# A change to a kernel

A Trainium2 kernel in Tile for eight cores. Each change is traced through the code before it is run; then its result is given, and at the end why.

## The inputs

From the reference program:

~~~python
kernel_name = 'mk_macaron_d1_jaxref_r8_591c04'
~~~

The reference program's inputs, by name, type and shape, before any split over the cores:

~~~text
L0_attn_x: bfloat16 [4, 512, 128]
L0_attn_Wa: bfloat16 [128, 16]
L0_attn_ba: bfloat16 [16]
L0_attn_We: bfloat16 [128, 16]
L0_attn_be: bfloat16 [16]
L0_attn_Wi: bfloat16 [128, 128]
L0_attn_Wo: bfloat16 [128, 128]
L0_attn_Wv: bfloat16 [128, 128]
L0_attn_Wout: bfloat16 [128, 128]
L0_attn_chi: bfloat16 [16]
L0_attn_beta_p: bfloat16 [16]
L0_attn_iv_p: bfloat16 [16]
L0_attn_ov_p: bfloat16 [16]
L0_ffn_gate_w: bfloat16 [128, 8]
L0_ffn_Wg: bfloat16 [8, 128, 256]
L0_ffn_Wu: bfloat16 [8, 128, 256]
L0_ffn_Wd: bfloat16 [8, 256, 128]
~~~

## The kernel

This version passes the check below. Lines that stand in the diff are not repeated here, as marked.

~~~python
# ... lines 1 to 3 stand in the diff
from concourse import mybir
from concourse.libnrt import (
    PhysicalAddress,
    get_dma_mask_from_physical,
    logical_to_physical_core_id,
    TRN2_NUM_CORES_PER_NODE as NODE,
)
BF = mybir.dt.bfloat16
F16 = mybir.dt.float16
F32 = mybir.dt.float32
# ... lines 14 to 24 stand in the diff
    c32[:, :128] = np.eye(128)
    for r in range(N_ROUNDS):
        step = float(FAN) ** -(r + 1)
        c32[:, 128 + r] = -(p % 16 + 1) * step
        c32[p, 136 + 8 * r + p // 16] = step
    c16 = np.zeros((128, 4, 128), np.float16)
    c16[:, 0] = np.eye(128)
    c16[:, 1] = (p[:, None] // 16 == p[None, :] // 16)
    for g in range(4):
        c16[p, 3, 16 * g + 4 * g + p // 32] = 1.0
    for j in p:
        c16[j, 2, j ^ 4] = -1.0 if j % 8 < 4 else 1.0
    return c32, c16
def kernel(tc, ins, outs):
    nc = tc.nc
    out = outs[0]
    V, S, T, G = nc.vector, nc.scalar, nc.tensor, nc.gpsimd
    ET = mybir.EngineType
    def route(arm, rank):
        node = arm.logical - arm.logical % 8
        pd = logical_to_physical_core_id((node + rank) % NODE, arm.node_id_4, trn_type="TRN2")
        pa = PhysicalAddress.from_phys(pd, node_id=arm.node_id_4)
        return pa, get_dma_mask_from_physical(arm.pa.phys, pd)
    def peer_send(cc, dst, src, sem):
        n = None
        for arm in tc.SwitchCoreId([ET.Pool], n=4 * NODE):
            pa, mask = route(arm, arm.logical % 8 ^ 1)
            k = bin(mask).count("1")
            assert n in (None, k)
            n = k
            cc.remote_dma(dst, src, remote_sem=sem, pid=pa.pnc, routing_id=pa.rid, dma_engine_mask=mask)
        cc.wait_inc(sem, n, acquire=[dst])
# ... lines 57 to 62 stand in the diff
        tc.sbuf_pool(name="rot", bufs=3) as rp,
        tc.psum_pool(name="psA", bufs=2) as pA,
        tc.psum_pool(name="psB", bufs=1) as pB,
        tc.psum_pool(name="psM", bufs=2) as pM,
# ... lines 67 to 90 stand in the diff
        nc.sync.dma_start(out=wqk[:, 1], in_=ins["L0_attn_Wo"][:, :])
        wv = cp.tile([128, 160], BF, name="wv")
        nc.sync.dma_start(out=wv[:, 0:128], in_=ins["L0_attn_Wv"][:, :])
        nc.sync.dma_start(out=wv[:, 128:144], in_=ins["L0_attn_We"][:, :])
        nc.sync.dma_start(out=wv[:, 144:160], in_=ins["L0_attn_Wa"][:, :])
        wo = cp.tile([128, 128], BF, name="wo")
        nc.sync.dma_start(out=wo[:], in_=ins["L0_attn_Wout"][:, :])
        brow = cp.tile([1, 160], BF, name="brow")
# ... lines 99 to 110 stand in the diff
        gw = cp.tile([128, 8], F32, name="gw")
        onesrow = cp.tile([1, 128], BF, name="onesrow")
        G.memset(onesrow[:], 1.0)
        eps = cp.tile([128, 1], F32, name="eps")
        G.memset(eps[:], 1e-5)
        wqkz = cp.tile([128, 2, 16, 32], BF, name="wqkz")
        G.memset(wqkz[:], 0.0)
# ... lines 118 to 200 stand in the diff
                cnt = wp.tile([128, N_ROUNDS], F32, name="cnt" + nm)
                ind = wp.tile([128, N_ROUNDS], F32, name="ind" + nm)
                ind16 = wp.tile([128, N_ROUNDS], F16, name="ind16" + nm)
                junk = wp.tile([128, 512], BF, name="junk" + nm)
# ... lines 205 to 214 stand in the diff
                tb = pM.tile([128, 512], F32, name="m", tag="m")
                def update(r):
                    last = r + 1 == N_ROUNDS
                    if not last:
                        V.tensor_scalar(out=ind16[:, r : r + 1], in0=cnt[:, r : r + 1], scalar1=-257.0, scalar2=None, op0=ALU.is_ge)
                        jp = pM.tile([128, 512], F32, name="m", tag="m")
                        T.matmul(jp[:, 0:1], lhsT=blk, rhs=ind16[:, r : r + 1], start=True, stop=True)
                    V.tensor_scalar(out=ind[:, r : r + 1], in0=cnt[:, r : r + 1], scalar1=-257.0, scalar2=None, op0=ALU.is_ge)
                    T.matmul(tb[:, 0:8], lhsT=ind[:, r : r + 1].to_broadcast([128, 128]),
                             rhs=c32[:, 136 + 8 * r : 144 + 8 * r], start=(r == 0), stop=last)
                    if not last:
                        step = -(float(FAN) ** -(r + 1))
                        V.scalar_tensor_tensor(out=thr[:, r + 1 : r + 2], in0=jp[:, 0:1], scalar=step,
                                               in1=bas[:, r : r + 1], op0=ALU.mult, op1=ALU.add)
                        V.scalar_tensor_tensor(out=lo[:, r + 1 : r + 2], in0=jp[:, 0:1], scalar=step,
                                               in1=lo[:, r : r + 1], op0=ALU.mult, op1=ALU.add)
                        if r + 2 < N_ROUNDS:
                            V.tensor_tensor(out=bas[:, r + 1 : r + 2], in0=lo[:, r + 1 : r + 2], in1=njv(r + 2), op=ALU.add)
# ... lines 233 to 328 stand in the diff
                pv = ps[:, 0 : 2 * n].rearrange("p (t n) -> p t n", n=n)
                for t in range(2):
                    T.matmul(pv[:, t], lhsT=src[:, t * 128 : (t + 1) * 128], rhs=wv[:, 0:n], start=True, stop=False)
                    T.matmul(pv[:, t], lhsT=onesrow[:], rhs=brow[:, 0:n], start=False, stop=True)
                ez = wp.tile([128, 2, n - 128], F32, name=f"ez{i}")
                S.activation(out=ez[:], in_=pv[:, :, 128:n], func=AF.Exp, scale=-1.0)
                V.tensor_scalar(out=ez[:], in0=ez[:], scalar1=1.0, scalar2=None, op0=ALU.add)
                ex = wp.tile([128, 2, 16], F32, name=f"ex{i}")
                V.reciprocal(ex[:], ez[:, :, 0:16])
                for t in range(2):
                    V.tensor_tensor(out=va[i][:, t, :, 0:8],
                                    in0=pv[:, t, 0:128].rearrange("p (h d) -> p h d", d=8),
                                    in1=ex[:, t].unsqueeze(2).to_broadcast([128, 16, 8]), op=ALU.mult)
# ... lines 342 to 349 stand in the diff
            def scores(u):
                i, pr = units[u]
                sps[u] = sp = pA.tile([128, 2, 2, 256], F32, name="a", tag="a")
                for kt in range(2):
                    for z in range(2):
                        hd = 2 * pr + z
                        g, r = hd // 4, hd % 4
                        rows = slice(32 * r, 32 * r + 32)
                        T.matmul(sp[:, z, kt], lhsT=kT[i][rows, g, kt * 128 : (kt + 1) * 128], rhs=qT[rows, g],
                                 start=True, stop=True, tile_position=(32 * r, 0))
            def attend(u):
                i, pr = units[u]
                pe = rp.tile([128, 2, 2, 256], BF, name="pe")
                S.activation(out=pe[:], in_=sps[u][:], func=AF.Exp, scale=float(1.0 / np.sqrt(8.0)))
                return pe
            def weigh(u, pe):
                i, pr = units[u]
                for z in range(2):
                    hd = 2 * pr + z
                    for kt in range(2):
                        for qt in range(2):
                            T.matmul(av[:, qt, hd, 0:10], lhsT=pe[:, z, kt, qt * 128 : (qt + 1) * 128],
                                     rhs=va[i][:, kt, hd], start=(u == 0 and z == kt == qt == 0), stop=True,
                                     skip_group_check=True)
            sq = wp.tile([128, 3, 4, 256], F16, name="sq")
            nm = wp.tile([16, 3], F32, name="nm")
            bad = wp.tile([16, 1], F32, name="bad")
            badi = wp.tile([1, 1], mybir.dt.int32, name="badi")
            def norms(k, src):
                V.tensor_tensor(out=sq[:, k], in0=src[:], in1=src[:], op=ALU.mult)
                ps = pM.tile([128, 512], F32, name="m", tag="m")
                for g in range(4):
                    T.matmul(ps[0:16, 0:256], lhsT=c16[:, 3, 16 * g : 16 * g + 16], rhs=sq[:, k, g],
                             start=(g == 0), stop=(g == 3))
                V.tensor_reduce(out=nm[:, k : k + 1], in_=ps[0:16, 0:256], op=ALU.max, axis=AX)
            def range_flag():
                V.tensor_tensor(out=nm[:, 1:2], in0=nm[:, 1:2], in1=nm[:, 2:3], op=ALU.max)
                V.tensor_tensor(out=nm[:, 0:1], in0=nm[:, 0:1], in1=nm[:, 1:2], op=ALU.mult)
# ... lines 388 to 394 stand in the diff
                sc = float(1.0 / np.sqrt(8.0))
                for hd in range(16):
                    g, r = hd // 4, hd % 4
                    rows = slice(32 * r, 32 * r + 32)
                    for qt in range(2):
                        sp = pA.tile([128, 2, 256], F32, name="s2", tag="a")
                        for i in range(2):
                            T.matmul(sp[:, i], lhsT=qT[rows, g, qt * 128 : (qt + 1) * 128], rhs=kT[i][rows, g],
                                     start=True, stop=True, tile_position=(32 * r, 0))
                        mx = rp.tile([128, 1], F32, name="mx")
                        V.tensor_reduce(out=mx[:], in_=sp[:], op=ALU.max, axis=mybir.AxisListType.XY, negate=True)
                        V.tensor_scalar(out=mx[:], in0=mx[:], scalar1=sc, scalar2=None, op0=ALU.mult)
                        pq = rp.tile([128, 2, 256], F16, name="pq")
                        S.activation(out=pq[:], in_=sp[:], func=AF.Exp, scale=sc, bias=mx[:])
                        tp = pM.tile([128, 4, 128], F16, name="m2", tag="m")
                        for k in range(4):
                            T.transpose(tp[:, k], pq[:, k // 2, (k % 2) * 128 : (k % 2) * 128 + 128], id16)
                        pk = rp.tile([128, 4, 128], F16, name="pk")
                        V.tensor_copy(pk[:], tp[:])
# ... lines 414 to 443 stand in the diff
            dn = wp.tile([128, 2, 16], F32, name="dn")
            V.tensor_tensor(out=dn[:], in0=apr[:], in1=av[:, :, :, 9], op=ALU.mult)
            V.tensor_tensor(out=dn[:], in0=dn[:], in1=av[:, :, :, 8], op=ALU.add)
            V.reciprocal(dn[:], dn[:])
            o = wp.tile([128, 2, 16, 8], F16, name="o")
            oTp = pM.tile([128, 256], F16, name="m2", tag="m")
            oT = wp.tile([128, 256], F16, name="oT")
            ao = pM.tile([128, 512], F32, name="m", tag="m")
            x2 = wp.tile([128, 2, 128], F32, name="x2")
            for t in range(2):
                V.tensor_tensor(out=o[:, t], in0=av[:, t, :, 0:8], in1=dn[:, t].unsqueeze(2).to_broadcast([128, 16, 8]),
                                op=ALU.mult)
                T.transpose(oTp[:, t * 128 : (t + 1) * 128], o[:, t].rearrange("p h d -> p (h d)"), id16)
            V.tensor_copy(oT[:], oTp[:])
# ... lines 458 to 464 stand in the diff
                                       op0=ALU.mult, op1=ALU.add)
            n_eng = 8
            for arm in tc.SwitchCoreId([ET.Pool], n=4 * NODE):
                me = arm.logical % 8
                if me == 0:
                    G.tensor_copy(gath[:, 0], xf[:])
                    cc.wait_inc(cc.sems[3], 7 * n_eng, acquire=[gath[:]])
                else:
                    pa, mask = route(arm, 0)
                    eng = [i for i in range(16) if mask >> i & 1][:n_eng]
                    assert len(eng) == n_eng
                    cc.remote_dma(gath[:, me], xf[:], remote_sem=cc.sems[3], pid=pa.pnc, routing_id=pa.rid,
                                  dma_engine_mask=sum(1 << i for i in eng))
        for q, eng in ((0, nc.sync), (1, nc.scalar)):
            eng.dma_start(
                out=out[2 * q : 2 * q + 2].rearrange("b (h p c) d -> p (b h) (c d)", h=2, c=2),
                in_=gath[:, 4 * q : 4 * q + 4],
            )
~~~

## The check

Each version is built for the chip and then run in the instruction-level simulator with its race detector on. The run must end, and the outputs must be finite and agree with the reference within bounds. A version can fail by a data race, a semaphore race, a deadlock, NaN or inf, wrong values, a read of memory that it has not written, or a refusal by the build. The simulator fills memory that was never written with NaN and refuses most reads of bytes that still belong to an earlier tile. Tile gives a tile its slot at its first write; tiles of one tag take their slots in the order in which the code first writes them, while other ready work may be reordered; a deadlock over slots is found when the kernel is built.

## Change 1, to the kernel above

~~~diff
--- before.py
+++ after.py
@@ -1,3 +1,4 @@
+import ml_dtypes
 import numpy as np
 import concourse.bass as bass
 import concourse.tile as tile
@@ -14,11 +15,12 @@
 ALU = mybir.AluOpType
 AF = mybir.ActivationFunctionType
 AX = mybir.AxisListType.X
+BF_NP = ml_dtypes.bfloat16
 N_ROUNDS = 5
 FAN = 17
 SAFE = 64.0
 def input_shard_spec():
-    return {"L0_attn_x": (("core_a", "core_b"), "hbm", None)}
+    return {"L0_attn_x": (("core_a", "core_b"), None, None)}
 def _consts():
     p = np.arange(128)
     c32 = np.zeros((128, 128 + 8 + 8 * N_ROUNDS), np.float32)
@@ -57,6 +59,7 @@
     c32_np, c16_np = _consts()
     c32_d = nc.inline_tensor(c32_np, name="c32")
     c16_d = nc.inline_tensor(c16_np, name="c16")
+    idb_d = nc.inline_tensor(np.eye(128).astype(BF_NP), name="idb")
     with (
         tc.sbuf_pool(name="const", bufs=1) as cp,
         tc.sbuf_pool(name="work", bufs=1) as wp,
@@ -67,24 +70,35 @@
     ):
         wrm = cp.tile([128, 512], BF, name="wrm")
         V.memset(wrm[:], 0.0)
-        S.preload_act_table_set("natural_log_exp_and_others")
-        xb = cp.tile([128, 2, 128], BF, name="xb")
-        nc.sync.dma_start(out=xb[:], in_=ins["L0_attn_x"][0].rearrange("(p c) d -> p c d", c=2))
+        xb = cp.tile([128, 4, 128], BF, name="xb")
+        for arm in tc.SwitchCoreId([ET.SP], n=4 * NODE):
+            for k in range(2):
+                hf = arm.logical % 2 ^ k
+                nc.sync.dma_start(
+                    out=xb[:, 2 * k : 2 * k + 2],
+                    in_=ins["L0_attn_x"][0, 256 * hf : 256 * hf + 256].rearrange("(p c) d -> p c d", c=2))
+        idb = cp.tile([128, 128], BF, name="idb")
+        nc.scalar.dma_start(out=idb[:], in_=idb_d[:, :])
+        gwb = cp.tile([128, 8], BF, name="gwb")
+        nc.scalar.dma_start(out=gwb[:], in_=ins["L0_ffn_gate_w"][:, :])
         c32 = cp.tile([128, 136 + 8 * N_ROUNDS], F32, name="c32s")
         nc.scalar.dma_start(out=c32[:], in_=c32_d[:, :])
-        gwb = cp.tile([128, 8], BF, name="gwb")
-        nc.sync.dma_start(out=gwb[:], in_=ins["L0_ffn_gate_w"][:, :])
+        c16 = cp.tile([128, 4, 128], F16, name="c16s")
+        nc.scalar.dma_start(out=c16[:], in_=c16_d[:, :, :])
+        S.preload_act_table_set("natural_log_exp_and_others")
         wg = cp.tile([128, 8, 256], BF, name="wg")
         wu = cp.tile([128, 8, 256], BF, name="wu")
         wd = cp.tile([128, 8, 2, 128], BF, name="wd")
-        c16 = cp.tile([128, 4, 128], F16, name="c16s")
         def load_experts(q):
             es = slice(4 * q, 4 * q + 4)
             nc.sync.dma_start(out=wg[:, es], in_=ins["L0_ffn_Wg"][es].rearrange("e d i -> d e i"))
             nc.sync.dma_start(out=wu[:, es], in_=ins["L0_ffn_Wu"][es].rearrange("e d i -> d e i"))
             nc.sync.dma_start(out=wd[:, es], in_=ins["L0_ffn_Wd"][es].rearrange("e (p h) d -> p e h d", h=2))
         load_experts(0)
-        nc.sync.dma_start(out=c16[:], in_=c16_d[:, :, :])
+        prm = cp.tile([128, 4], BF, name="prm")
+        for i, nm in enumerate(["L0_attn_beta_p", "L0_attn_iv_p", "L0_attn_ov_p", "L0_attn_chi"]):
+            src = ins[nm][:].unsqueeze(1).unsqueeze(2).to_broadcast([16, 8, 1])
+            nc.sync.dma_start(out=prm[:, i : i + 1], in_=src)
         load_experts(1)
         wqk = cp.tile([128, 2, 128], BF, name="wqk")
         nc.sync.dma_start(out=wqk[:, 0], in_=ins["L0_attn_Wi"][:, :])
@@ -99,12 +113,8 @@
         G.memset(brow[:], 0.0)
         nc.sync.dma_start(out=brow[:, 128:144], in_=ins["L0_attn_be"][:].unsqueeze(0))
         nc.sync.dma_start(out=brow[:, 144:160], in_=ins["L0_attn_ba"][:].unsqueeze(0))
-        prm = cp.tile([128, 4], BF, name="prm")
-        for i, nm in enumerate(["L0_attn_beta_p", "L0_attn_iv_p", "L0_attn_ov_p", "L0_attn_chi"]):
-            src = ins[nm][:].unsqueeze(1).unsqueeze(2).to_broadcast([16, 8, 1])
-            nc.sync.dma_start(out=prm[:, i : i + 1], in_=src)
         id32 = c32[:, 0:128]
-        ones32 = cp.tile([16, 1], F32, name="ones32")
+        ones32 = cp.tile([128, 128], F32, name="ones32")
         G.memset(ones32[:], 1.0)
         id16 = c16[:, 0]
         blk = c16[:, 1]
@@ -118,83 +128,119 @@
         va = [wp.tile([128, 2, 16, 10], F16, name=f"va{i}") for i in range(2)]
         for i in range(2):
             G.memset(va[i][:, :, :, 9:10], 1.0)
-        affo = [wp.tile([128, 2, 8], F32, name=f"affo{i}") for i in range(2)]
+        affo = wp.tile([128, 2, 8], F32, name="affo")
         xTo = wp.tile([128, 256], F16, name="xTo")
         gath = wp.tile([128, 8, 256], BF, name="gath")
         V.memzero(gath[:])
         with tc.collective(
             replica_groups=[list(range(8))],
-            shared_outs=[affo[0][:], affo[1][:], xTo[:], gath[:]],
+            shared_outs=[affo[:], xTo[:], gath[:]],
             sems=4,
         ) as cc, tc.manual_schedule(engines={ET.PE, ET.Activation, ET.DVE, ET.Pool}):
             wps = pM.tile([128, 512], F32, name="m", tag="m")
-            for _ in range(12):
+            for _ in range(4):
                 T.matmul(wps[:], lhsT=wrm[:, 0:128], rhs=wrm[:], start=True, stop=True)
-            def layernorm_T(x, nm, want32):
-                st = wp.tile([128, 2, 6], F32, name="st" + nm)
-                mv = wp.tile([128, 2, 2], F32, name="mv" + nm)
-                rs = wp.tile([128, 2], F32, name="rs" + nm)
-                for t in range(2):
+            def rstd(rs, mv):
+                S.activation(out=rs, in_=mv, func=AF.Ln, bias=eps[:])
+                S.activation(out=rs, in_=rs, func=AF.Exp, scale=-0.5)
+            def center_gate():
+                V.tensor_copy(gw[:], gwb[:])
+                ps = pM.tile([128, 512], F32, name="m", tag="m")
+                T.matmul(ps[:, 0:8], lhsT=ones32[:], rhs=gw[:], start=True, stop=True)
+                V.scalar_tensor_tensor(out=gw[:], in0=ps[:, 0:8], scalar=-1.0 / 128, in1=gw[:], op0=ALU.mult, op1=ALU.add)
+            def ffn(x, nt, idx, nm, tail):
+                full = nt == 4
+                st = wp.tile([128, nt, 6], F32, name="st" + nm)
+                mv = wp.tile([128, nt, 2], F32, name="mv" + nm)
+                rs = wp.tile([128, nt], F32, name="rs" + nm)
+                x32 = wp.tile([128, nt, 128], F32, name="x32" + nm)
+                raw = pM.tile([128, nt, 128], x.dtype, name="m", tag="m")
+                for t in range(nt):
+                    T.transpose(raw[:, t], x[:, t], idx)
+                for t in range(nt):
                     V.bn_stats(st[:, t], x[:, t])
-                for t in range(2):
+                for t in range(nt):
                     V.bn_aggr(mv[:, t], st[:, t])
-                S.activation(out=rs[:], in_=mv[:, :, 1], func=AF.Ln, bias=eps[:])
-                S.activation(out=rs[:], in_=rs[:], func=AF.Exp, scale=-0.5)
-                xn = wp.tile([128, 2, 128], F32, name="xn" + nm)
-                ps = pM.tile([128, 512], F32, name="m", tag="m")
-                for t in range(2):
-                    V.tensor_scalar(out=xn[:, t], in0=x[:, t], scalar1=mv[:, t, 0:1], scalar2=rs[:, t : t + 1],
-                                    op0=ALU.subtract, op1=ALU.mult)
-                    T.transpose(ps[:, t * 128 : (t + 1) * 128], xn[:, t], id32)
-                x32 = None
-                if want32:
-                    x32 = wp.tile([128, 256], F32, name="x32" + nm)
-                    S.copy(x32[:], ps[:, 0:256])
-                x16 = wp.tile([128, 256], F16, name="x16" + nm)
-                V.tensor_copy(x16[:], ps[:, 0:256])
-                return x16, x32
-            def ffn(x, nm, ao, sem, after_silu):
-                x16, x32 = layernorm_T(x, nm, True)
+                if full:
+                    center_gate()
+                S.copy(x32[:], raw[:])
+                rstd(rs[:], mv[:, :, 1])
                 lg = pM.tile([128, 512], F32, name="m", tag="m")
-                for t in range(2):
-                    T.matmul(lg[:, 8 * t : 8 * t + 8], lhsT=x32[:, t * 128 : (t + 1) * 128], rhs=gw[:],
-                             start=True, stop=True)
-                mx = wp.tile([128, 2], F32, name="mx" + nm)
-                lgv = lg[:, 0:16].rearrange("p (t e) -> p t e", e=8)
-                V.tensor_reduce(out=mx[:], in_=lgv, op=ALU.max, axis=AX, negate=True)
-                aff = wp.tile([128, 2, 8], F32, name="aff" + nm)
-                den = wp.tile([128, 2], F32, name="den" + nm)
-                for t in range(2):
-                    S.activation(out=aff[:, t], in_=lgv[:, t], func=AF.Exp, bias=mx[:, t : t + 1])
+                lgv = lg[:, 0 : 8 * nt].rearrange("p (t e) -> p t e", e=8)
+                for t in range(nt):
+                    T.matmul(lgv[:, t], lhsT=x32[:, t], rhs=gw[:], start=True, stop=True)
+                mx = wp.tile([128, nt], F32, name="mx" + nm)
+                z = wp.tile([128, nt, 8], F32, name="z" + nm)
+                aff = wp.tile([128, nt, 8], F32, name="aff" + nm)
+                den = wp.tile([128, nt], F32, name="den" + nm)
+                bc = lambda a: a.unsqueeze(2).to_broadcast([128, nt, 8])
+                V.tensor_reduce(out=mx[:], in_=lgv, op=ALU.max, axis=AX)
+                V.tensor_tensor(out=z[:], in0=lgv, in1=bc(mx[:]), op=ALU.subtract)
+                V.tensor_tensor(out=z[:], in0=z[:], in1=bc(rs[:]), op=ALU.mult)
+                S.activation(out=aff[:], in_=z[:], func=AF.Exp)
+                if full:
+                    sigmoids()
                 S.preload_act_table(AF.Silu)
+                xn = wp.tile([128, 2, 128], F16, name="xn" + nm)
+                xps = pM.tile([128, 2, 128], F16, name="m", tag="m")
+                V.tensor_scalar(out=xn[:, 0], in0=x[:, 0], scalar1=mv[:, 0, 0:1], scalar2=rs[:, 0:1],
+                                op0=ALU.subtract, op1=ALU.mult)
+                T.transpose(xps[:, 0], xn[:, 0], id16)
                 V.tensor_reduce(out=den[:], in_=aff[:], op=ALU.add, axis=AX)
                 V.reciprocal(den[:], den[:])
-                V.tensor_tensor(out=aff[:], in0=aff[:], in1=den[:].unsqueeze(2).to_broadcast([128, 2, 8]), op=ALU.mult)
-                peer_send(cc, ao[:], aff[:], sem)
                 rep = wp.tile([128, 4, 8, 16], F32, name="rep" + nm)
-                V.tensor_copy(rep[:, 0:2], aff[:].unsqueeze(3).to_broadcast([128, 2, 8, 16]))
-                y = wp.tile([128, 2, 128, 8], F16, name="y" + nm)
+                if full:
+                    V.tensor_tensor(out=rep[:], in0=aff[:].unsqueeze(3).to_broadcast([128, 4, 8, 16]),
+                                    in1=den[:].unsqueeze(2).unsqueeze(3).to_broadcast([128, 4, 8, 16]), op=ALU.mult)
+                    V.tensor_tensor(out=aff[:], in0=aff[:], in1=bc(den[:]), op=ALU.mult)
+                else:
+                    V.tensor_tensor(out=aff[:], in0=aff[:], in1=bc(den[:]), op=ALU.mult)
+                    V.tensor_copy(rep[:, 0:2], aff[:].unsqueeze(3).to_broadcast([128, 2, 8, 16]))
+                at = pB.tile([128, 4, 128], F32, name="at", tag="at")
+                def aff_T(t):
+                    T.transpose(at[:, t], rep[:, t].rearrange("p e j -> p (e j)"), id32)
+                if not full:
+                    peer_send(cc, affo[:], aff[:], cc.sems[2])
+                V.tensor_scalar(out=xn[:, 1], in0=x[:, 1], scalar1=mv[:, 1, 0:1], scalar2=rs[:, 1:2],
+                                op0=ALU.subtract, op1=ALU.mult)
+                T.transpose(xps[:, 1], xn[:, 1], id16)
+                for t in range(nt):
+                    aff_T(t)
+                x16 = wp.tile([128, 2, 128], F16, name="x16" + nm)
+                V.tensor_copy(x16[:], xps[:])
+                y = wp.tile([128, 2, 128, 4], F16, name="y" + nm)
+                yw = wp.tile([128, 2, 128, 8], F16, name="yw" + nm)
                 gus, yps, hs, sls = {}, {}, {}, {}
                 def pe_gu(e):
+                    if e > 7:
+                        return
                     gus[e] = gu = pA.tile([128, 2, 2, 256], F32, name="a", tag="a")
                     for k, w in enumerate((wg, wu)):
                         for hf in range(2):
-                            T.matmul(gu[:, k, hf], lhsT=w[:, e, hf::2], rhs=x16[:], start=True, stop=True)
+                            T.matmul(gu[:, k, hf], lhsT=w[:, e, hf::2], rhs=x16[:].rearrange("p t n -> p (t n)"),
+                                     start=True, stop=True)
                 def silu(e):
+                    if e > 7:
+                        return
                     sls[e] = rp.tile([128, 2, 256], F16, name="sl")
                     S.activation(out=sls[e][:], in_=gus[e][:, 0], func=AF.Silu)
-                def mul_h(e):
+                def back(e):
                     hs[e] = rp.tile([128, 2, 256], F16, name="h")
                     V.tensor_tensor(out=hs[e][:], in0=sls[e][:], in1=gus[e][:, 1], op=ALU.mult)
-                def pe_y(e):
                     if e % 2 == 0:
                         yps[e // 2] = pB.tile([128, 2, 2, 128], F32, name="yp", tag="y")
                     for t in range(2):
                         for hf in range(2):
                             T.matmul(yps[e // 2][:, e % 2, t], lhsT=hs[e][:, hf, t * 128 : (t + 1) * 128], rhs=wd[:, e, hf],
                                      start=(hf == 0), stop=(hf == 1))
+                    pe_gu(e + 2)
                 def y_out(q):
                     S.copy(y[:, :, :, 2 * q : 2 * q + 2].rearrange("p t d e -> p e t d"), yps[q][:])
+                def y_weigh(q):
+                    for t in range(2):
+                        V.tensor_tensor(out=yw[:, t, :, 2 * q : 2 * q + 2].rearrange("p d e -> p e d"), in0=yps[q][:, :, t],
+                                        in1=w16[:, t, 2 * q : 2 * q + 2].unsqueeze(2).to_broadcast([128, 2, 128]),
+                                        op=ALU.mult)
                 lo = wp.tile([128, N_ROUNDS], F32, name="lo" + nm)
                 thr = wp.tile([128, N_ROUNDS], F32, name="thr" + nm)
                 bas = wp.tile([128, N_ROUNDS], F32, name="bas" + nm)
@@ -205,10 +251,6 @@
                 G.memset(lo[:, 0:1], 0.0)
                 njv = lambda r: c32[:, 128 + r : 129 + r]
                 G.tensor_tensor(out=bas[:, 0:1], in0=lo[:, 0:1], in1=njv(1), op=ALU.add)
-                at = pB.tile([128, 512], F32, name="at", tag="at")
-                def rep_T(k):
-                    for t in (2 * k, 2 * k + 1):
-                        T.transpose(at[:, t * 128 : (t + 1) * 128], rep[:, t].rearrange("p e j -> p (e j)"), id32)
                 def count(r):
                     th = njv(0) if r == 0 else thr[:, r : r + 1]
                     S.activation(out=junk[:], in_=at[:], func=AF.Sign, bias=th, accum_out=cnt[:, r : r + 1])
@@ -233,96 +275,103 @@
                 w = wp.tile([128, 2, 8], F32, name="w" + nm)
                 w16 = wp.tile([128, 2, 8], F16, name="w16" + nm)
                 def weights():
-                    V.tensor_tensor(out=w[:], in0=aff[:], in1=tb[:, 0:8].unsqueeze(1).to_broadcast([128, 2, 8]), op=ALU.is_ge)
-                    V.tensor_tensor(out=w16[:], in0=w[:], in1=aff[:], op=ALU.mult)
+                    V.tensor_tensor(out=w[:], in0=aff[:, 0:2], in1=tb[:, 0:8].unsqueeze(1).to_broadcast([128, 2, 8]), op=ALU.is_ge)
+                    V.tensor_tensor(out=w16[:], in0=w[:], in1=aff[:, 0:2], op=ALU.mult)
                 pe_gu(0)
-                rep_T(0)
                 pe_gu(1)
                 silu(0)
-                mul_h(0)
-                V.tensor_copy(rep[:, 2:4], ao[:].unsqueeze(3).to_broadcast([128, 2, 8, 16]))
-                silu(1)
-                rep_T(1)
-                pe_y(0)
-                pe_gu(2)
+                k = 0
+                if not full:
+                    back(0)
+                    silu(1)
+                    back(1)
+                    silu(2)
+                    k = 2
+                    V.tensor_copy(rep[:, 2:4], affo[:].unsqueeze(3).to_broadcast([128, 2, 8, 16]))
+                    for t in range(2):
+                        aff_T(2 + t)
+                    y_out(0)
                 count(0)
-                mul_h(1)
                 for r in range(N_ROUNDS - 1):
-                    silu(r + 2)
                     update(r)
-                    pe_y(r + 1)
-                    if r + 3 < 8:
-                        pe_gu(r + 3)
-                    if r % 2 == 0:
-                        y_out(r // 2)
+                    silu(k + 1)
                     count(r + 1)
-                    mul_h(r + 2)
-                silu(6)
-                update(4)
+                    back(k)
+                    if k % 2 == 1 and k < 4:
+                        y_out(k // 2)
+                    if k == 5:
+                        late = True
+                    k += 1
+                update(N_ROUNDS - 1)
                 weights()
-                pe_y(5)
-                y_out(2)
-                pe_gu(7)
-                mul_h(6)
-                silu(7)
-                mul_h(7)
-                after_silu()
-                yw = wp.tile([128, 2, 128, 8], F16, name="yw" + nm)
-                for t in range(2):
-                    V.tensor_tensor(out=yw[:, t, :, 0:6], in0=y[:, t, :, 0:6],
-                                    in1=w16[:, t, 0:6].unsqueeze(1).to_broadcast([128, 128, 6]), op=ALU.mult)
-                pe_y(6)
-                pe_y(7)
+                while k < 8:
+                    silu(k + 1)
+                    back(k)
+                    if k % 2 == 1:
+                        y_weigh(k // 2)
+                    k += 1
+                    if k == 7:
+                        tail()
+                        for t in range(2):
+                            V.tensor_tensor(out=yw[:, t, :, 0:4], in0=y[:, t],
+                                            in1=w16[:, t, 0:4].unsqueeze(1).to_broadcast([128, 128, 4]), op=ALU.mult)
                 acc = pM.tile([128, 2, 128], F32, name="m", tag="m")
                 for t in range(2):
-                    V.tensor_tensor(out=yw[:, t, :, 6:8].rearrange("p d e -> p e d"), in0=yps[3][:, :, t],
-                                    in1=w16[:, t, 6:8].unsqueeze(2).to_broadcast([128, 2, 128]), op=ALU.mult)
                     for e in range(8):
                         T.matmul(acc[:, t], lhsT=id16, rhs=yw[:, t, :, e], start=(e == 0), stop=(e == 7))
                 return acc
-            def fold_wout():
-                sg = cp.tile([128, 4], F32, name="sgp")
+            sg = cp.tile([128, 4], F32, name="sgp")
+            gain = cp.tile([128, 1], F32, name="gain")
+            ang = cp.tile([128, 2], F32, name="ang")
+            cs = cp.tile([128, 2], F32, name="cs")
+            rot = cp.tile([128, 2, 128], F16, name="rotm")
+            def sigmoids():
                 S.activation(out=sg[:, 0:3], in_=prm[:, 0:3], func=AF.Exp, scale=-1.0)
                 S.activation(out=sg[:, 3:4], in_=prm[:, 3:4], func=AF.Exp, scale=-2.0)
-                G.tensor_scalar(out=sg[:], in0=sg[:], scalar1=1.0, scalar2=None, op0=ALU.add)
+            def rotation():
+                V.tensor_scalar(out=sg[:], in0=sg[:], scalar1=1.0, scalar2=None, op0=ALU.add)
                 V.reciprocal(sg[:], sg[:])
-                gain = cp.tile([128, 1], F32, name="gain")
-                ang = cp.tile([128, 2], F32, name="ang")
                 G.tensor_scalar(out=ang[:, 0:1], in0=sg[:, 0:1], scalar1=-float(np.pi), scalar2=float(np.pi / 2),
                                 op0=ALU.mult, op1=ALU.add)
                 G.tensor_scalar(out=ang[:, 1:2], in0=sg[:, 0:1], scalar1=float(np.pi), scalar2=None, op0=ALU.mult)
+                S.activation(out=cs[:], in_=ang[:], func=AF.Sin)
+                S.preload_act_table_set("natural_log_exp_and_others")
                 G.tensor_scalar(out=sg[:, 3:4], in0=sg[:, 3:4], scalar1=2.0, scalar2=-1.0, op0=ALU.mult, op1=ALU.add)
                 G.tensor_mul(gain[:], sg[:, 1:2], sg[:, 2:3])
                 G.tensor_mul(gain[:], gain[:], sg[:, 3:4])
-                cs = cp.tile([128, 2], F32, name="cs")
-                S.activation(out=cs[:], in_=ang[:], func=AF.Sin)
-                S.preload_act_table_set("natural_log_exp_and_others")
                 G.tensor_scalar(out=cs[:], in0=cs[:], scalar1=gain[:], scalar2=None, op0=ALU.mult)
-                rot = cp.tile([128, 2, 128], F16, name="rotm")
                 G.tensor_scalar(out=rot[:, 0], in0=c16[:, 2], scalar1=cs[:, 1:2], scalar2=None, op0=ALU.mult)
                 G.tensor_scalar(out=rot[:, 1], in0=id16, scalar1=cs[:, 0:1], scalar2=None, op0=ALU.mult)
-                return rot
-            xr = wp.tile([128, 2, 128], F32, name="x0")
-            V.tensor_copy(xr[:], xb[:])
-            V.tensor_copy(gw[:], gwb[:])
             G.tensor_copy(wqkz[:, :, :, 0:8], wqk[:].rearrange("p a (h i) -> p a h i", i=8))
-            rots = []
-            acc = ffn(xr, "f1", affo[0], cc.sems[0], lambda: rots.append(fold_wout()))
+            acc = ffn(xb, 4, idb[:], "f1", rotation)
             x1 = wp.tile([128, 2, 128], F32, name="x1")
+            st = wp.tile([128, 2, 6], F32, name="sta")
+            mv = wp.tile([128, 2, 2], F32, name="mva")
+            rs = wp.tile([128, 2], F32, name="rsa")
+            xn = wp.tile([128, 2, 128], F16, name="xna")
+            xTt = wp.tile([128, 2, 128], F16, name="xTt")
+            xT = xTt[:].rearrange("p t n -> p (t n)")
+            xps = pM.tile([128, 2, 128], F16, name="m", tag="m")
             for t in range(2):
-                V.scalar_tensor_tensor(out=x1[:, t], in0=acc[:, t], scalar=0.5, in1=xr[:, t], op0=ALU.mult, op1=ALU.add)
-            xT, _ = layernorm_T(x1, "at", False)
-            peer_send(cc, xTo[:], xT[:], cc.sems[1])
+                V.scalar_tensor_tensor(out=x1[:, t], in0=acc[:, t], scalar=0.5, in1=xb[:, t], op0=ALU.mult, op1=ALU.add)
+                V.bn_stats(st[:, t], x1[:, t])
+                V.bn_aggr(mv[:, t], st[:, t])
+                rstd(rs[:, t : t + 1], mv[:, t, 1:2])
+            for t in range(2):
+                V.tensor_scalar(out=xn[:, t], in0=x1[:, t], scalar1=mv[:, t, 0:1], scalar2=rs[:, t : t + 1],
+                                op0=ALU.subtract, op1=ALU.mult)
+                T.transpose(xps[:, t], xn[:, t], id16)
+            V.tensor_copy(xTt[:], xps[:])
+            peer_send(cc, xTo[:], xT, cc.sems[1])
             qT = wp.tile([128, 4, 256], F16, name="qT")
             kT = [wp.tile([128, 4, 256], F16, name=f"kT{i}") for i in range(2)]
             apr = wp.tile([128, 2, 16], F32, name="apr")
-            def project(dst, which, src, cpy):
-                ps = pA.tile([128, 4, 256], F32, name="a", tag="a")
-                for g in range(4):
-                    T.matmul(ps[:, g], lhsT=wqkz[:, which, 4 * g : 4 * g + 4].rearrange("p h i -> p (h i)"), rhs=src,
-                             start=True, stop=True)
-                for g in (0, 2):
-                    cpy(dst[:, g : g + 2], ps[:, g : g + 2])
+            def project(dst, which, src, half, cpy):
+                ps = pA.tile([128, 2, 256], F32, name="a", tag="a")
+                for g in range(2):
+                    T.matmul(ps[:, g], lhsT=wqkz[:, which, 4 * (2 * half + g) : 4 * (2 * half + g) + 4].rearrange("p h i -> p (h i)"),
+                             rhs=src, start=True, stop=True)
+                cpy(dst[:, 2 * half : 2 * half + 2], ps[:])
             def values(i, src):
                 n = 160 if i == 0 else 144
                 ps = pM.tile([128, 512], F32, name="m", tag="m")
@@ -342,8 +391,8 @@
                 G.tensor_copy(va[i][:, :, :, 8], ex[:])
                 if i == 0:
                     G.tensor_scalar(out=apr[:], in0=ez[:, :, 16:32], scalar1=1e-8, scalar2=None, op0=ALU.mult)
-            project(qT, 0, xT[:], V.tensor_copy)
-            project(kT[0], 1, xT[:], S.copy)
+            project(qT, 0, xT, 0, V.tensor_copy)
+            project(kT[0], 1, xT, 0, S.copy)
             av = pB.tile([128, 2, 16, 16], F32, name="av", tag="y")
             units = [(i, pr) for i in range(2) for pr in range(8)]
             sps = {}
@@ -388,7 +437,7 @@
                 V.tensor_scalar(out=bad[:], in0=nm[:, 0:1], scalar1=8.0 * SAFE * SAFE, scalar2=None, op0=ALU.is_le)
                 V.tensor_scalar(out=bad[:], in0=bad[:], scalar1=-1.0, scalar2=1.0, op0=ALU.mult, op1=ALU.add)
                 ps = pM.tile([128, 512], F32, name="m", tag="m")
-                T.matmul(ps[0:1, 0:1], lhsT=bad[:], rhs=ones32[:],
+                T.matmul(ps[0:1, 0:1], lhsT=bad[:], rhs=ones32[0:16, 0:1],
                          start=True, stop=True)
                 V.tensor_copy(badi[:], ps[0:1, 0:1])
             def attend_with_max(av):
@@ -414,30 +463,41 @@
                         for k in range(4):
                             T.matmul(av[:, qt, hd, 0:10], lhsT=pk[:, k], rhs=va[k // 2][:, k % 2, hd],
                                      start=(hd == qt == k == 0), stop=True, skip_group_check=True)
+            def fold_wout():
+                V.tensor_tensor(out=rot[:, 0], in0=rot[:, 0], in1=rot[:, 1], op=ALU.add)
+                wop = pM.tile([128, 512], F32, name="m", tag="m")
+                T.matmul(wop[:, 0:128], lhsT=rot[:, 0], rhs=wo[:], start=True, stop=True)
+                V.tensor_copy(woutp[:], wop[:, 0:128])
+            woutp = cp.tile([128, 128], F16, name="woutp")
             scores(0)
+            project(qT, 0, xT, 1, V.tensor_copy)
+            project(kT[0], 1, xT, 1, V.tensor_copy)
             values(0, xT)
-            norms(0, qT)
-            norms(1, kT[0])
-            scores(1)
-            pend = None
             for u in range(16):
                 pe = attend(u)
-                if u == 1:
-                    project(kT[1], 1, xTo[:], V.tensor_copy)
+                if u == 0:
+                    scores(1)
+                    scores(2)
+                if u == 2:
+                    project(kT[1], 1, xTo[:], 0, V.tensor_copy)
+                if u == 3:
+                    project(kT[1], 1, xTo[:], 1, V.tensor_copy)
+                if u == 4:
                     values(1, xTo)
-                if u == 2:
+                if u + 3 < 16 and u > 0:
+                    pass
+                if 0 < u < 14:
+                    scores(u + 2)
+                weigh(u, pe)
+                if u == 6:
+                    norms(0, qT)
+                if u == 7:
+                    norms(1, kT[0])
+                if u == 8:
                     norms(2, kT[1])
                     range_flag()
-                if u + 2 < 16:
-                    scores(u + 2)
-                weigh(u, pe)
-                if u == 4:
-                    rot = rots[0]
-                    V.tensor_tensor(out=rot[:, 0], in0=rot[:, 0], in1=rot[:, 1], op=ALU.add)
-                    wop = pM.tile([128, 512], F32, name="m", tag="m")
-                    T.matmul(wop[:, 0:128], lhsT=rot[:, 0], rhs=wo[:], start=True, stop=True)
-                    woutp = cp.tile([128, 128], F16, name="woutp")
-                    V.tensor_copy(woutp[:], wop[:, 0:128])
+                if u == 9:
+                    fold_wout()
             flag = nc.values_load(badi[:], engines=[ET.PE, ET.Activation, ET.DVE], min_val=0, max_val=16)
             with tc.If(flag > 0, preferred_fallthrough_block=False):
                 attend_with_max(av)
@@ -458,7 +518,7 @@
             for t in range(2):
                 T.matmul(ao[:, t * 128 : (t + 1) * 128], lhsT=oT[:, t * 128 : (t + 1) * 128], rhs=woutp[:], start=True, stop=True)
                 V.tensor_tensor(out=x2[:, t], in0=ao[:, t * 128 : (t + 1) * 128], in1=x1[:, t], op=ALU.add)
-            acc = ffn(x2, "f2", affo[1], cc.sems[2], lambda: None)
+            acc = ffn(x2, 2, id32, "f2", lambda: None)
             xf = wp.tile([128, 256], BF, name="xf")
             for t in range(2):
                 V.scalar_tensor_tensor(out=xf[:, t * 128 : (t + 1) * 128], in0=acc[:, t], scalar=0.5, in1=x2[:, t],
~~~

### Trace

1. Hunks in order, facts only.
 - Header: adds `ml_dtypes` and `BF_NP`; the second axis of `input_shard_spec` goes from `"hbm"` to `None`.
 - Constants: adds `idb_d`.
 - Loads: `xb` becomes [128,4,128], loaded in `SwitchCoreId([ET.SP])` arms; `idb`, `gwb`, `c16` go to the scalar queue; `prm` moves earlier; `ones32` grows to [128,128].
 - `affo` becomes a single tile; `sems[0]` is no longer used.
 - `ffn` is rewritten: `raw`, centred `gw`, `z`, `rep`, `at`, `xps`; `y` shrinks to 4 experts, `yw` keeps 8, and `y_weigh` is new. Tags "m", "a", "y", "at".
 - Expert loop: a counter `k` drives `silu`, `back`, `y_out`, `y_weigh`.
 - `fold_wout` is split into `sigmoids`, `rotation`, `fold_wout`.
 - - Attention: halved `project`, moved `scores(1)`, moved `norms`.
 - The `ffn` call for f2 changes.

2. Input halves. `hf = arm.logical % 2 ^ k` puts the core's own 256 rows in `xb[:, 0:2]` and the other half in `xb[:, 2:4]`. The output view `"b (h p c) d -> p (b h) (c d)"` with `gath[:, me]` gives h = me % 2, so the own half agrees. Every arm writes all four column groups. The first write of `xb` is inside arms, and the printed code shows nothing that leaves a path without it.

3. Gate. `ones32` (memset by Pool) times `gw` gives column sums on all 128 partitions; the next line subtracts 1/128 of them. Then rs·(x·gwc) equals the normalised logits, since the mean drops out. `z` is formed as (lg−max)·rs before the Exp, which is the same softmax. `gw` is centred only when `full`, in f1, and f2 reuses it. The raw transpose of bf16 goes to a bf16 PSUM tile in 128-element runs; the Trainium skill's PSUM page says even, unit-step runs starting on 4-byte boundaries land at their own addresses. Legal.

4. PSUM space. "a" is 2 slots of 4 KiB = 4 banks, "at" 1, "y" 1, "m" 2: 8 banks. `raw` is 1 KiB in both calls. Full but legal.

5. Do the "m" slots deadlock? The order is `raw`, centre `ps`, `lg`, `xps`, then `jp`, `tb`. `raw` frees after `S.copy(x32[:], raw[:])`, `ps` after the `scalar_tensor_tensor`, `lg` after `z`, `xps` after the `x16` copy. `tb` holds one slot through `weights()`, while four `jp` tiles pass through the other in turn. That same pattern in the passing kernel needs allocation from whichever slot is free, not a fixed rotation. Closed by those reads.

6. Does `project(kT[0], 1, xT, 1, ...)` hang on `scores(0)`? `scores(0)` holds an "a" slot until `attend(0)` on ACT, which sits behind the `ez` Exp of `values(0, xT)`, which needs PE work after that `project`. The half-1 `qT` tile frees its own slot after `V.tensor_copy`, so the half-1 `kT` tile takes that one without waiting for `attend(0)`. At u=0, `scores(1)` takes the `kT` slot and `scores(2)` the one freed by `attend(0)`, already issued. No cycle.

7. Attention coverage. `scores(0)` uses g=0, in half 0. Then 1 and 2 at u=0, and `scores(u + 2)` for u=1..13 gives 3..15: all 16. `kT[1]` is projected at u=2 and 3, `va[1]` at u=4, and first needed by `scores(8)` at u=6 and `weigh(8)`. `range_flag` at u=8 follows all three `norms`. `woutp` is written at u=9, read after the loop. Closed.

8. Remote traffic. `sems[1]` carries xT, `sems[2]` affo, `sems[3]` the gather, each used once. `affo` is written once by the peer, and `peer_send` waits with `acquire=[dst]` before `rep[:, 2:4]` reads it. No semaphore is shared.

9. Count input. `at` is now [128,4,128] while `junk` is [128,512]: 512 elements each. Does the builder want equal shapes in `S.activation(out=junk[:], in_=at[:], ...)`? The printed code does not say, so no verdict rests on it.

10. Expert loop for f1, k starting at 0, `N_ROUNDS - 1` = 4 trips.
 - r=0: `silu(1)`, `back(0)`. r=1: `back(1)`, `y_out(0)`. r=2: `back(2)`. r=3: `back(3)`, `y_out(1)`. k=4.
 - While: k=4 `back(4)`; k=5 `back(5)`, `y_weigh(2)`; k=6 `back(6)`, then k=7 runs `tail()` and the weighing of `yw[..., 0:4]`; last trip `back(7)`, `y_weigh(3)`.
 `yw` columns 0:4, 4:6 and 6:8 are all written. `silu(7)` precedes the Sin of `rotation`. f1 is complete.

11. Expert loop for f2. The `if not full` branch runs `back(0)`, `back(1)`, `y_out(0)` and sets k=2.
 - r=0: `silu(3)`, `back(2)`, k=3.
 - r=1: `silu(4)`, `back(3)`, k is 3, so `y_out(1)`; k=4.
 - r=2: `silu(5)`, `back(4)`, k=5.
 - r=3: `silu(6)`, `back(5)`; the test `k % 2 == 1 and k < 4` fails for 5; only `late = True` runs; k=6.
 - While: k=6 `silu(7)`, `back(6)`, even, no weigh; k=7, `tail()`, `yw[..., 0:4]`. Then `back(7)`, `y_weigh(3)` writes `yw[..., 6:8]`.
 Who then calls `y_weigh(2)`? The only call is in the while loop at odd k, which sees only 7 here.

12. Does anything use `late`? In the printed lines it is set and never read. Step 10's call at k=5 existed only because f1 leaves the round loop at k=4. So experts 4 and 5 of f2 go to `yps[2]` and are never read. `yps[3]` still gets the single "y" slot, since the last access to `yps[2]` is a matmul, so no hang hides this.

13. What is in `yw[:, t, :, 4:6]` for f2? `yw` is named `"yw" + nm`, hence `ywf2`, a separate tile of the one-buffer `work` pool; f1's columns are in `ywf1`. No memset covers it. The final loop `for e in range(8): T.matmul(acc[:, t], lhsT=id16, rhs=yw[:, t, :, e], ...)` reads e=4 and e=5. The bytes were never written, so the simulator holds NaN there. Identity times NaN accumulates NaN into every element of `acc`; `xf` takes it, then `gath` and `out`.

14. Weighing. The gap in f2 is certain on every schedule and every core, as it follows from Python loop counts at build time. The shape difference of step 9 is only an open question. The slot orders, semaphores and halves close. The unwritten columns are not another tile's bytes, so the expected symptom is the NaN fill reaching `acc` and the output; naming it as an unwritten read is the close alternative. Forecast: failure by NaN in the second feed-forward's accumulation.

Verdict before the run: it produces NaN or inf (chance of passing: 4 in 100).

### Result

The version read memory that it had not written, or went out of bounds.

~~~text
concourse.bass_interp.WorkerFailure: Worker process crashed during simulation: 5 (exit code 1), 6 (exit code 1)
Worker 5 raised RuntimeError: Attempt to read data for sbuf tensor ywf2_3531 (id: 220) accessed memory that's uninitialized
(The other workers' errors are in this exception's `raised`, and on stderr.)
~~~

## Trying a fix

Steps 11 to 13 found this fault. Worker 5's tensor `ywf2_3531` (id 220) is f2's `yw`, whose columns 4:6 lack the `y_weigh(2)` call. The header names workers 5 and 6, but prints only worker 5's error. The call must follow `weights()`, and it is placed before `back(6)`.

~~~diff
--- before.py
+++ after.py
@@ -300,9 +300,9 @@
                     if k % 2 == 1 and k < 4:
                         y_out(k // 2)
-                    if k == 5:
-                        late = True
                     k += 1
                 update(N_ROUNDS - 1)
                 weights()
+                if k == 6:
+                    y_weigh(2)
                 while k < 8:
                     silu(k + 1)
~~~

f1 leaves the rounds at k=4 and keeps its call; f2 leaves at 6 and now weighs experts 4 and 5 after `w16` exists. `yps[2]` is read before `back(6)` first writes `yps[3]` in the single "y" slot, so no cycle arises, and no space is added. The failing read stood near the end; what remains unproved is the gather, the values and any race that the stop hid. Chance of passing: 88 in 100.

The patched version passed the check.

The run confirms the patch: `y_weigh(2)` now fills columns 4:6 of f2's `yw`, and the outputs agree with the reference; the patched version was not run on a chip. It cures the fault and gives up no part of the change, since the deleted `late` was never read. The call stands in DVE order before the multiply of `back(6)`.

## Why change 1 failed

The deciding rule, a refusal of uninitialised bytes, comes from the message; the gap comes from the code. Before the change both calls ran one fixed order: `y_out(2)` filled the third pair and one product per `t` weighed columns 0:6, whichever call it was. A chip would be harmed (not run): whatever lies in `ywf2` would be summed into `acc`, and experts 4 and 5 would be lost.

The trace in hindsight. The forecast had the right cause and the wrong symptom. Steps 11 and 12 decided it, and their `k` counts recount correctly.

Step 13 is false at "Identity times NaN accumulates NaN into every element of `acc`": the read of `ywf2` was refused as uninitialised, so its next claim, that `xf`, `gath` and `out` take the NaN, is false too. Step 14 is false at "failure by NaN in the second feed-forward's accumulation": the failure was that unwritten read, which it set aside as "the close alternative".

The runs settle step 9: the build accepted the differing shapes of `junk` and `at`, and the patched version keeps them and passes. They also give steps 5 and 6 no build deadlock; step 5 inferred allocation from a free slot from the same pattern in the passing kernel. The patched version's pass shows no second fault behind the first.

To carry over. When one expert loop serves two calls with different starting counters, list for each call which column pairs every writer covers before the final sum. An unwritten SBUF column read as a matmul's `rhs` is refused at its read here, before any NaN can spread.
